# A change to a kernel

A Trainium2 kernel in raw Bass. Each change is traced through the code before it is run; then its result is given, and at the end why.

## The inputs

From the reference program:

~~~python
kernel_name = 'mk_flamingo_gated_d1_seqx_r4_1e13eb'
~~~

The reference program's inputs, by name, type and shape:

~~~text
x: float32 [2, 1024, 256]
ctx_1024: float32 [2, 77, 256]
g_xattn: float32 [1]
g_ffn: float32 [1]
L0_xattn_Wq: float32 [256, 512]
L0_xattn_Wk: float32 [256, 512]
L0_xattn_Wv: float32 [256, 512]
L0_xattn_Wo: float32 [512, 256]
L0_xattn_bo: float32 [256]
L0_ffn_w1: float32 [1024, 256]
L0_ffn_b1: float32 [1024]
L0_ffn_w2: float32 [256, 1024]
L0_ffn_b2: float32 [256]
~~~

## The kernel

This version passes the check below. Parts that the changes do not touch are left out, as marked.

~~~python
from contextlib import ExitStack
import concourse.bass as bass
from concourse import mybir
ALU = mybir.AluOpType
ACT = mybir.ActivationFunctionType
AX = mybir.AxisListType
F32 = mybir.dt.float32
BF16 = mybir.dt.bfloat16
F32R = mybir.dt.float32r
I8 = mybir.dt.int8
P = 128
B, N, D = 2, 1024, 256
M = 77
H, HD = 8, 64
INNER = H * HD
F = 1024
DK = D // P
PAIRS = H // 2
HALF = H // 2 * M
HM = H * M
MP = 2 * M
MW = 80
VW = 2 * MW
HMP = H * MW
MC = HMP // P
FC = F // P
TB = N // P
TILES = B * TB
TP = TILES // 2
SCALE = float(HD) ** -0.5
EPS = 1e-5
AQ, WQ = 16.0, 64.0
WARM = 7
FIRST_OF = tuple(range(0, TILES, 2))
K_LAST = TILES - 4
HEAD0 = 1
WIN = 32
assert HEAD0 + M <= MW and HMP % P == 0 and VW % WIN == 0 and P % WIN == 0
PARTS = ((0, 0), (0, 1), (1, 0))
def flamingo_kernel(nc, x, ctx_in, g_xattn, g_ffn, wq, wk, wv, wo, bo, w1, b1, w2, b2, out):
    x_v = x.rearrange("b (p t) d -> p b t d", p=P)
    out_v = out.rearrange("b (p t) d -> p b t d", p=P)
    with ExitStack() as stack:
        def sb(name, shape, dt=F32):
            return stack.enter_context(nc.sbuf_tensor(name, shape, dt))
        def ps(name, shape):
            return stack.enter_context(nc.psum_tensor(name, shape, F32))
        def sem(name):
            return stack.enter_context(nc.semaphore(name))
# ... lines 50 to 52 left out
        wk_sb = sb("wk_sb", [P, DK, INNER])
        wv_sb = sb("wv_sb", [P, DK, INNER])
# ... lines 55 to 61 left out
        ident = sb("ident", [P, P])
        ident_b = sb("ident_b", [P, P], BF16)
        mhalf = sb("mhalf", [P, 4])
        ctxT = sb("ctxT", [P, DK, MP])
        wqT = sb("wqT", [P, PAIRS, D])
        kT = sb("kT", [P, PAIRS, MP])
        vz = sb("vz", [P, B, PAIRS, VW])
        a_sb = sb("a_sb", [P, 2, B, DK, HM], F32R)
        u_sb = sb("u_sb", [P, 2, B * MC, D], F32R)
        full = sb("full", [P, HM])
        w1q = sb("w1q", [P, FC, D], I8)
        w2q = sb("w2q", [P, DK, F], I8)
        w1T = sb("w1T", [P, DK, F], BF16)
# ... lines 75 to 84 left out
        xn = sb("xn", [P, 2, D])
# ... lines 86 to 100 left out
        sc_ps = ps("sc_ps", [P, 2, 512])
        tr_ps = ps("tr_ps", [P, 1024])
        h_ps = ps("h_ps", [P, 2, 512])
        of_ps = ps("of_ps", [P, 2, 512])
# ... lines 105 to 110 left out
        tr_banks = tr_ps[:, :].rearrange("p (a m) -> p a m", a=2)
# ... lines 112 to 115 left out
        def yT_of(T):
            return yT_last[T] if T in yT_last else yT_ps
        def ffn_of(T):
            return ffn_last[T] if T in ffn_last else ffn_ps
        def head_blocks(z, j, q):
            at = q * (z.shape[3] // 2) + (HEAD0 if z.shape[3] == VW else 0)
            return z[HD * q:HD * q + HD, :, 2 * j:2 * j + 2, at:at + M].rearrange("p b c m -> p c b m")
        def probs_v(T):
            return probs[:, T % 2, :].rearrange("p (h m) -> p h m", m=MW)[:, :, HEAD0:HEAD0 + M]
        def pair_bank(j, q):
            return tr_ps[HD * q:HD * q + HD, 512 * j:512 * j + 2 * MP].rearrange("p (c b m) -> p c b m", c=2, b=B)
        a_banks = {(0, 0): sc_ps[:, :, 0:HALF], (0, 1): of_ps[:, :, 0:HALF],
                   (1, 0): h_ps[:, :, 0:HALF], (1, 1): h_ps[:, :, 0:HALF]}
        def a_of(b, c, part):
            return a_sb[:, part, b, c, :].rearrange("p (a m) -> p a m", a=2)
        def u_of(b, n, part):
            return u_sb[:, part, MC * b + 2 * n:MC * b + min(2 * n + 2, MC), :].rearrange("p c n -> p (c n)")
        u_banks = {(0, 0): h_ps[:, 0, :], (0, 1): h_ps[:, 1, :], (0, 2): ffn_ps,
# ... lines 134 to 136 left out
        wk_in, wq_in, wv_in, wo_in, w1_in, w2_in = (sem(n) for n in (
            "wk_in", "wq_in", "wv_in", "wo_in", "w1_in", "w2_in"))
# ... lines 139 to 142 left out
        k_psum, k_ready = sem("k_psum"), sem("k_ready")
        wqT_psum, wqT_ready = sem("wqT_psum"), sem("wqT_ready")
        a_psum, a_high, a_ready = sem("a_psum"), sem("a_high"), sem("a_ready")
        v_psum, v01_ready, v23_ready = sem("v_psum"), sem("v01_ready"), sem("v23_ready")
        u_psum, u_high, u_ready = sem("u_psum"), sem("u_high"), sem("u_ready")
        tg_ready, bo_high, bo_rows = sem("tg_ready"), sem("bo_high"), sem("bo_rows")
        w1_rounded, w2_rounded, wT_psum, w1T_ready, w2T_ready = (sem(n) for n in (
            "w1_rounded", "w2_rounded", "wT_psum", "w1T_ready", "w2T_ready"))
        b1_step, b1_ready, b2_step, b2_ready = sem("b1_step"), sem("b1_ready"), sem("b2_step"), sem("b2_ready")
        st1_done, mv1_ready, ve1_ready, rstd1_ready = (sem(n) for n in (
            "st1_done", "mv1_ready", "ve1_ready", "rstd1_ready"))
        copied, copied_low = sem("copied"), sem("copied_low")
        xn_first, xn_ready, xT_psum, xT_high, xT_ready = sem("xn_first"), sem("xn_ready"), sem("xT_psum"), sem("xT_high"), sem("xT_ready")
        scores_ready, max_ready, centered, exp_done = sem("scores_ready"), sem("max_ready"), sem("centered"), sem("exp_done")
        den_ready, rden_ready, probs_ready = sem("den_ready"), sem("rden_ready"), sem("probs_ready")
# ... lines 158 to 167 left out
        def live(T):
            return 0 <= T < TILES
# ... lines 170 to 199 left out
        def _(pool):
# ... lines 201 to 207 left out
            def rstd_first(first, end):
                t = slice(first, end)
                pool.wait_ge(mv1_ready, end)
                if first == 0:
                    pool.wait_ge(consts, 2)
                nc.gpsimd.tensor_scalar(ve1[:, t], mv1[:, t, 1], EPS, 1.0, ALU.add, ALU.mult).then_inc(ve1_ready, 1)
                pool.wait_ge(ve1_ready, len([T for T in FIRST_OF if T <= first]))
                nc.gpsimd.tensor_tensor(rstd1[:, t], ve1[:, t], mhalf[:, 0:end - first], ALU.pow).then_inc(rstd1_ready, end - first)
            def softmax_scale(T):
                pool.wait_ge(rden_ready, T + 1)
                nc.gpsimd.tensor_tensor(probs_v(T), probs_v(T), rden[:, T % 2, :].unsqueeze(2).to_broadcast([P, H, M]),
                                        ALU.mult).then_inc(probs_ready, 1)
            def normalise_second(T):
                i = T % 2
                pool.wait_ge(mv2_ready, T + 1)
                nc.gpsimd.tensor_scalar(ve2[:, i, :], mv2[:, i, 1:2], EPS, 1.0 / (AQ * AQ), ALU.add, ALU.mult).then_inc(ve2_ready, 1)
                nc.gpsimd.tensor_scalar(nm2[:, i, :], mv2[:, i, 0:1], -1.0, 1.0, ALU.mult, ALU.mult).then_inc(ve2_ready, 1)
                pool.wait_ge(ve2_ready, 2 * T + 2)
                nc.gpsimd.tensor_tensor(rstd2[:, i, :], ve2[:, i, :], mhalf[:, 0:1], ALU.pow).then_inc(rstd2_ready, 1)
                pool.wait_ge(rstd2_ready, T + 1)
                if T >= 2:
                    pool.wait_ge(yT_psum, T - 1)
                nc.gpsimd.tensor_scalar(yq[:, i, :], x_sb[:, T, :], nm2[:, i, 0:1], rstd2[:, i, 0:1],
                                        ALU.add, ALU.mult).then_inc(yq_ready, 1)
            def a_low(c, n):
                pool.wait_ge(copied, n)
                nc.gpsimd.tensor_tensor(a_sb[:, 1, 1, c, :], full[:, :], a_sb[:, 0, 1, c, :].bitcast(F32),
                                        ALU.subtract).then_inc(copied_low, 1)
            def u_low(n):
                pool.wait_ge(copied, 3)
                nc.gpsimd.tensor_tensor(u_of(1, n, 1), full[:, 0:2 * D], u_of(1, n, 0).bitcast(F32),
                                        ALU.subtract).then_inc(copied_low, 1)
            def bias_rows():
                pool.wait_ge(bo_in, 16)
                pool.wait_ge(u_ready, 1)
                nc.gpsimd.tensor_copy(u_sb[0:1, 0, 0, :], bo_sb[:, :]).then_inc(bo_high, 1)
                pool.wait_ge(bo_high, 1)
                nc.gpsimd.tensor_tensor(u_sb[0:1, 1, 0, :], bo_sb[:, :], u_sb[0:1, 0, 0, :].bitcast(F32),
                                        ALU.subtract).then_inc(bo_rows, 1)
            def bias_rows_again():
                pool.wait_ge(bo_rows, 1)
                pool.wait_ge(u_ready, 4)
                nc.gpsimd.tensor_copy(u_sb[0:1, :, MC, :], u_sb[0:1, :, 0, :].bitcast(F32)).then_inc(bo_rows, 1)
            def hidden_widen(k, n):
                p, half = k // 2, k % 2
                pool.wait_ge(hid_rounded, 2 * k + 1 + n if k <= K_LAST else K_LAST + k + 2)
                c = 4 * half + 2 * n
                nc.gpsimd.tensor_copy(hid[:, p, c:c + 2, :, :].rearrange("p c i r -> p (c i r)"),
                                      hid_q[:, (2 * k + n) % 4, :]).then_inc(hid_ready, 1)
            def hidden_bias():
                pool.wait_ge(b1_in, 16)
                nc.gpsimd.tensor_scalar(b1q[:, :], b1_sb[:, :], WQ, 1.0, ALU.mult, ALU.mult).then_inc(b1_step, 1)
                pool.wait_ge(b1_step, 1)
                nc.gpsimd.tensor_scalar(b1z[:, :], b1q[:, :], AQ / WQ, 1.0, ALU.mult, ALU.mult).then_inc(b1_ready, 1)
            def output_bias():
                pool.wait_ge(b2_in, 16)
                nc.gpsimd.tensor_scalar(b2q[:, :], b2_sb[:, :], WQ, 1.0, ALU.mult, ALU.mult).then_inc(b2_step, 1)
                pool.wait_ge(b2_step, 1)
                pool.wait_ge(tg_ready, 1)
                nc.gpsimd.tensor_scalar(b2_gated[:, :], b2q[:, :], 1.0 / WQ, tg[:, 1:2], ALU.mult, ALU.mult).then_inc(b2_ready, 1)
            def add_bias(T):
                if T == 0:
                    pool.wait_ge(b2_ready, 1)
                pool.wait_ge(yq_ready, T + 1)
                nc.gpsimd.tensor_tensor(x_sb[:, T, :], x_sb[:, T, :], b2_gated[:, :], ALU.add).then_inc(bias_added, 1)
            rstd_first(0, 2)
            rstd_first(2, 4)
            rstd_first(4, 6)
            softmax_scale(0)
            bias_rows()
            hidden_bias()
            output_bias()
            for s in range(TILES):
                if live(s - 1):
                    normalise_second(s - 1)
                if live(s + 1):
                    softmax_scale(s + 1)
                if s in (0, 1):
                    a_low(s, s + 1)
                if s % 2 == 1 and 3 <= s < TILES - 4:
                    rstd_first(s + 3, s + 5)
                if s == 3:
                    u_low(1)
                if s == 5:
                    bias_rows_again()
                if s >= 4:
# ... lines 294 to 303 left out
        def _(act):
            def xT_copy(T):
                act.wait_ge(xT_psum, T + 1)
                nc.scalar.copy(xT[:, T % 2, 0, :, :].rearrange("p c n -> p (c n)"), xT_ps).then_inc(xT_high, 1)
            def minus_centred(T):
                act.wait_ge(mv1_ready, T + 1)
                act.wait_ge(xT_psum, T - 1)
                nc.scalar.activation(xn[:, T % 2, :], x_sb[:, T, :], ACT.Identity, bias=mv1[:, T, 0:1],
                                     scale=-1.0).then_inc(xn_ready, 1)
            def exponentials(T):
                act.wait_ge(rstd1_ready, T + 1)
                act.wait_ge(centered, T + 1)
                nc.scalar.activation(probs_v(T), probs_v(T), ACT.Exp, scale=rstd1[:, T:T + 1]).then_inc(exp_done, 1)
            def a_copy(b, c):
                act.wait_ge(a_psum, DK * b + c + 1)
                nc.scalar.copy(a_of(b, c, 0), a_banks[b, c]).then_inc(a_high, 1)
            def u_copy(b, n):
                act.wait_ge(u_psum, 3 * b + n + 1)
                nc.scalar.copy(u_of(b, n, 0), u_banks[b, n]).then_inc(u_high, 1)
            def pT_copy(T):
                act.wait_ge(pT_psum, T + 1)
                nc.scalar.copy(pT[:, T % 2, 0, :], pT_ps).then_inc(pT_high, 1)
            def hidden_round(k, n):
                p, half = k // 2, k % 2
                act.wait_ge(hid_psum, 2 * k + n + 1)
                if k == K_LAST + 2:
                    act.wait_ge(hid_ready_dve, 1)
                elif k == K_LAST + 3:
                    act.wait_ge(hid_ready, 2 * K_LAST + 1)
                elif k >= 2:
                    act.wait_ge(hid_ready, 2 * k + n - 3)
# ... lines 335 to 339 left out
            def rowsT_second(T):
                act.wait_ge(yT_psum, T + 1)
                nc.scalar.copy(x2T[:, T // 2, :, T % 2, :],
                               yT_of(T).bitcast(I8).rearrange("p (r c) -> p c r", c=DK)).then_inc(x2T_ready, 1)
            def round_weights(w_in, w_sb, w_q, done):
                act.wait_ge(w_in, 16)
                src, dst = w_sb[:, :, :].rearrange("p a b -> p (a b)"), w_q[:, :, :].rearrange("p a b -> p (a b)")
                for h in range(2):
                    nc.scalar.activation(dst[:, 1024 * h:1024 * h + 1024], src[:, 1024 * h:1024 * h + 1024], ACT.Copy,
                                         scale=WQ).then_inc(done, 1)
            def w1T_copy():
                act.wait_ge(wT_psum, 1)
                src = wT_ps.bitcast(I8).rearrange("p (n c) -> p c n", c=DK)
                for c in range(DK):
                    nc.scalar.activation(w1T[:, c, :], src[:, c, :], ACT.Copy, scale=1 / WQ).then_inc(w1T_ready, 1)
            def w2T_copy():
# ... lines 356 to 358 left out
                for e in range(2):
                    nc.scalar.activation(dst[:, e, :, :], src[:, e, :, :], ACT.Copy, scale=1 / (WQ * AQ)).then_inc(w2T_ready, 1)
            act.dma_start(ctx_sb[:, 1, :], ctx_in[1, :, :]).then_inc(ctx_in_sb, 16)
            act.wait_ge(ctxT_psum, 1)
            nc.scalar.copy(ctxT[:, :, :].rearrange("p c n -> p (c n)"), sc_ps[:, 0, 0:DK * MP]).then_inc(ctxT_ready, 1)
            for j in range(2):
                act.wait_ge(k_psum, j + 1)
                nc.scalar.copy(kT[:, 2 * j:2 * j + 2, :].rearrange("p c m -> p (c m)"),
                               tr_ps[:, 512 * j:512 * j + 2 * MP]).then_inc(k_ready, 1)
            for j in range(2):
                act.wait_ge(wqT_psum, j + 1)
                nc.scalar.activation(wqT[:, 2 * j:2 * j + 2, :].rearrange("p c n -> p (c n)"), h_ps[:, j, :], ACT.Copy,
                                     scale=-SCALE).then_inc(wqT_ready, 1)
            a_copy(0, 0)
            a_copy(0, 1)
            act.wait_ge(xT_psum, 2)
            nc.scalar.copy(xT[:, :, 0, :, :].rearrange("p i c n -> p i (c n)"),
                           h_ps[:, 0, :].rearrange("p (i n) -> p i n", i=2)).then_inc(xT_high, 2)
            act.wait_ge(vz_zero, 1)
            act.wait_ge(v_psum, 1)
            for q in range(2):
                nc.scalar.copy(head_blocks(vz, 0, q), pair_bank(0, q)).then_inc(v01_ready, 1)
            minus_centred(2)
            minus_centred(3)
            act.wait_ge(v_psum, 2)
            for q in range(2):
                nc.scalar.copy(head_blocks(vz, 1, q), pair_bank(0, q)).then_inc(v23_ready, 1)
            xT_copy(2)
            exponentials(0)
            minus_centred(4)
            act.wait_ge(g_in, 32)
            nc.scalar.activation(tg[:, :], g_sb[:, :], ACT.Tanh).then_inc(tg_ready, 1)
            u_copy(0, 0)
            u_copy(0, 1)
            u_copy(0, 2)
            for s in range(TILES):
                if s == 0:
                    pT_copy(0)
                    xT_copy(3)
                if live(s + 1):
                    exponentials(s + 1)
                if s > 0:
                    pT_copy(s)
                if live(s + 3) and s > 0:
                    xT_copy(s + 3)
                if live(s + 4) and s > 0:
                    minus_centred(s + 4)
                if s == 0:
                    a_copy(1, 0)
                    nc.scalar.copy(full[:, :].rearrange("p (a m) -> p a m", a=2), a_banks[1, 0]).then_inc(copied, 1)
                    round_weights(w1_in, w1_sb, w1q, w1_rounded)
                if s == 1:
                    a_copy(1, 1)
                    act.wait_ge(copied_low, 1)
                    nc.scalar.copy(full[:, :].rearrange("p (a m) -> p a m", a=2), a_banks[1, 1]).then_inc(copied, 1)
                    w1T_copy()
                if s == 3:
                    u_copy(1, 0)
                    u_copy(1, 1)
                    act.wait_ge(copied_low, 2)
                    nc.scalar.copy(full[:, 0:2 * D], u_banks[1, 1]).then_inc(copied, 1)
                    u_copy(1, 2)
                if s == 4:
                    act.wait_ge(b1_ready, 1)
                if s >= 4:
                    hidden_round(s - 4, 0)
# ... lines 425 to 440 left out
        def _(dve):
# ... lines 442 to 447 left out
            def stats_first(first, end):
                dve.wait_ge(x_in[min(first, TB) // 2], 16)
                for T in range(first, end):
                    nc.vector.bn_stats(st1[:, T, :], x_sb[:, T, :]).then_inc(st1_done, 1)
                for T in range(first, end):
                    dve.wait_ge(st1_done, T + 1)
                    nc.vector.bn_aggr(mv1[:, T, :], st1[:, T, :]).then_inc(mv1_ready, 1)
            def center(T):
                i = T % 2
                dve.wait_ge(scores_ready, T + 1)
                nc.vector.tensor_reduce(mx[:, i, :].rearrange("p (a h) -> p a h", a=2), sc_v, AX.X,
                                        ALU.max).then_inc(max_ready, 1)
                dve.wait_ge(max_ready, T + 1)
                if T >= 2:
                    dve.wait_ge(pT_psum, T - 1)
                nc.vector.tensor_tensor(probs_v(T).rearrange("p (h a) m -> p a h m", a=2), sc_v,
                                        mx[:, i, :].rearrange("p (a h) -> p a h", a=2).unsqueeze(3)
                                        .to_broadcast([P, 2, H // 2, M]), ALU.subtract).then_inc(centered, 1)
            def denominators(T):
                i = T % 2
                dve.wait_ge(exp_done, T + 1)
                nc.vector.tensor_reduce(den[:, i, :], probs_v(T), AX.X,
                                        ALU.add).then_inc(den_ready, 1)
                dve.wait_ge(den_ready, T + 1)
                nc.vector.reciprocal(rden[:, i, :], den[:, i, :]).then_inc(rden_ready, 1)
            def a_low(b, c):
                dve.wait_ge(a_high, DK * b + c + 1)
                nc.vector.tensor_tensor(a_of(b, c, 1), a_banks[b, c], a_of(b, c, 0).bitcast(F32), ALU.subtract).then_inc(a_ready, 1)
            def u_low(b, n):
                dve.wait_ge(u_high, 3 * b + n + 1)
                nc.vector.tensor_tensor(u_of(b, n, 1), u_banks[b, n], u_of(b, n, 0).bitcast(F32), ALU.subtract).then_inc(u_ready, 1)
            def rowsT_low(T):
                i = T % 2
                dve.wait_ge(xT_high, T + 1)
                nc.vector.tensor_tensor(xT[:, i, 1, :, :].rearrange("p c n -> p (c n)"), xT_ps,
                                        xT[:, i, 0, :, :].rearrange("p c n -> p (c n)").bitcast(F32),
                                        ALU.subtract).then_inc(xT_ready, 1)
            def probsT_low(T):
                dve.wait_ge(pT_high, T + 1)
                if live(T + 3):
                    dve.wait_ge(xT_high, T + 4)
                nc.vector.tensor_tensor(pT[:, T % 2, 1, :], pT_ps, pT[:, T % 2, 0, :].bitcast(F32),
                                        ALU.subtract).then_inc(pT_low, 1)
            def residual(T):
                dve.wait_ge(attn_psum, T + 1)
                nc.vector.scalar_tensor_tensor(out=x_sb[:, T, :], in0=attn_ps, scalar=tg[:, 0:1], in1=x_sb[:, T, :],
                                               op0=ALU.mult, op1=ALU.add).then_inc(x1_ready, 1)
            def stats_second(T):
                dve.wait_ge(x1_ready, T + 1)
                nc.vector.bn_stats(st2[:, T % 2, :], x_sb[:, T, :]).then_inc(st2_done, 1)
                dve.wait_ge(st2_done, T + 1)
                nc.vector.bn_aggr(mv2[:, T % 2, :], st2[:, T % 2, :]).then_inc(mv2_ready, 1)
            def result(T):
                dve.wait_ge(bias_added, T + 1)
                dve.wait_ge(ffn_psum, T + 1)
                nc.vector.scalar_tensor_tensor(out=x_sb[:, T, :], in0=ffn_of(T), scalar=tg[:, 1:2], in1=x_sb[:, T, :],
                                               op0=ALU.mult, op1=ALU.add).then_inc(result_ready, 1)
# ... lines 505 to 515 left out
            def hidden_widen(k, n):
                if k == K_LAST:
                    dve.wait_ge(hid_rounded, 2 * k + n + 1)
                else:
                    dve.wait_ge(hid_rounded_dve, k - K_LAST)
                c = 4 * (k % 2) + 2 * n
                nc.vector.tensor_copy(hid[:, k // 2, c:c + 2, :, :].rearrange("p c i r -> p (c i r)"),
                                      hid_q[:, (2 * k + n) % 4, :]).then_inc(hid_ready_dve, 1)
            stats_first(0, 2)
            for T in range(2):
                dve.wait_ge(mv1_ready, T + 1)
                nc.vector.tensor_scalar(xn[:, T, :], x_sb[:, T, :], mv1[:, T, 0:1], -1.0, ALU.subtract,
                                        ALU.mult).then_inc(xn_first, 1)
            a_low(0, 0)
            a_low(0, 1)
            dve.wait_ge(xT_high, 2)
            nc.vector.tensor_tensor(xT[:, :, 1, :, :].rearrange("p i c n -> p i (c n)"),
                                    h_ps[:, 0, :].rearrange("p (i n) -> p i n", i=2),
                                    xT[:, :, 0, :, :].rearrange("p i c n -> p i (c n)").bitcast(F32),
                                    ALU.subtract).then_inc(xT_ready, 2)
            stats_first(2, 4)
            center(0)
            stats_first(4, 6)
            rowsT_low(2)
            denominators(0)
            center(1)
            u_low(0, 0)
            u_low(0, 1)
            u_low(0, 2)
            dve.wait_ge(tg_ready, 1)
            for s in range(TILES):
                if live(s - 1):
                    residual(s - 1)
                    stats_second(s - 1)
                if live(s + 1) and s > 0:
                    denominators(s + 1)
                probsT_low(s)
                if live(s + 3):
                    rowsT_low(s + 3)
                if s == 0:
                    denominators(1)
                if s in (3, 4):
                    u_low(1, 2 * (s - 3))
                if live(s - 6):
                    result(s - 6)
                if 1 <= s and live(s + 5):
# ... lines 562 to 580 left out
        def _(pe):
            def warm_up(cols):
                nc.tensor.matmul(of_ps[:, 1, 0:cols], nc.const_aps.tensor(1.0, [P, P], BF16),
                                 nc.const_aps.tensor(1.0, [P, cols], BF16), start=True, stop=True)
            def keysT(w, done, pairs, bank):
                for j in pairs:
                    at = 512 * bank + MP * (j % 2)
                    for c in range(DK):
                        ins = nc.tensor.matmul(tr_ps[:, at:at + MP], w[:, c, P * j:P * j + P], ctxT[:, c, :],
                                               start=(c == 0), stop=(c == DK - 1))
                ins.then_inc(done, 1)
            def score_weights(b, c, pairs):
                for j in pairs:
                    for q in range(2):
                        rows = slice(HD * q, HD * q + HD)
                        ins = nc.tensor.matmul(a_banks[b, c][:, q, M * j:M * j + M], wqT[rows, j, P * c:P * c + P],
                                               kT[rows, j, M * b:M * b + M], start=True, stop=True, tile_position=(HD * q, 0))
                if PAIRS - 1 in pairs:
                    ins.then_inc(a_psum, 1)
            def output_weights(b):
                for g in range(HMP // WIN):
                    j, col = g // (VW // WIN), WIN * (g % (VW // WIN))
                    c, row = g // (P // WIN), WIN * (g % (P // WIN))
                    if (b, j, col) == (0, 2, 0):
                        pe.wait_ge(v23_ready, 2)
                    dst = u_banks[b, c // 2][:, D * (c % 2):D * (c % 2) + D]
                    ins = nc.tensor.matmul(dst[row:row + WIN, :], vz[:, b, j, col:col + WIN], wo_sb[:, j, :],
                                           start=True, stop=True, tile_position=(0, row))
                    if row + WIN == P and (c % 2 == 1 or c == MC - 1):
                        ins.then_inc(u_psum, 1)
            def probsT_read(T):
                pe.wait_ge(pT_low, T + 1)
            def rowsT(T):
                pe.wait_ge(xn_ready, T - 1)
                pe.wait_ge(xT_ready, T)
                if T >= 4:
                    probsT_read(T - 4)
                for c in range(DK):
                    ins = nc.tensor.transpose(xT_ps[:, P * c:P * c + P], xn[:, T % 2, P * c:P * c + P], ident[:, :])
                ins.then_inc(xT_psum, 1)
            def scores(T):
                pe.wait_ge(xT_high, T + 1)
                if T >= 1:
                    pe.wait_ge(centered, T)
                if T == TB:
                    pe.wait_ge(copied_low, DK)
                for p, q in PARTS:
                    if q == 1 and T == 0:
                        pe.wait_ge(a_ready, 2)
                    if p == 1:
                        pe.wait_ge(xT_ready, T + 1)
                    for c in range(DK):
                        for a in range(2):
                            first, last = (c, p, q) == (0, *PARTS[0]), (c, p, q) == (DK - 1, *PARTS[-1])
                            ins = nc.tensor.matmul(sc_ps[:, a, 0:HALF], xT[:, T % 2, p, c, :],
                                                   a_sb[:, q, T // TB, c, HALF * a:HALF * a + HALF], start=first, stop=last)
                ins.then_inc(scores_ready, 1)
            def probsT(T):
                pe.wait_ge(probs_ready, T + 1)
                if T > 0:
                    probsT_read(T - 1)
                else:
                    pe.wait_ge(pad_set, 6)
                pe.wait_ge(xT_ready, min(T + 3, TILES))
                for c in range(MC):
                    ins = nc.tensor.transpose(pT_ps[:, P * c:P * c + P], probs[:, T % 2, P * c:P * c + P], ident[:, :])
                ins.then_inc(pT_psum, 1)
            def attend(T):
# ... lines 649 to 653 left out
                if T == 0:
                    pe.wait_ge(u_ready, 3)
                    pe.wait_ge(bo_rows, 1)
                if T == TB:
                    pe.wait_ge(u_ready, 5)
                    pe.wait_ge(bo_rows, 2)
                    pe.wait_ge(copied_low, DK + 1)
                for p, q in PARTS:
                    if p == 1:
                        pe.wait_ge(pT_low, T + 1)
# ... lines 664 to 668 left out
            def quantisedT(T):
                pe.wait_ge(yq_ready, T + 1)
                pe.wait_ge(x1_ready, min(T + 2, TILES))
                ins = nc.tensor.transpose(yT_of(T).bitcast(BF16), yq[:, T % 2, :].bitcast(BF16), ident_b[:, :])
                ins.then_inc(yT_psum, 1)
            def hidden(k):
                p, half = k // 2, k % 2
                pe.wait_ge(x2T_ready, 2 * p + 2)
                if k == 0:
                    pe.wait_ge(w1T_ready, 2)
                    pe.wait_ge(u_ready, 4)
                    pe.wait_ge(copied, 3)
                for n in range(2):
                    if k > K_LAST + 1:
                        pe.wait_ge(*((hid_rounded, K_LAST + k + 1) if n == 0 else (hid_rounded_dve, k - K_LAST - 1)))
                    elif k > 0:
                        pe.wait_ge(hid_rounded, 2 * k + n - 1)
                    for c in range(2):
                        chunk = 4 * half + 2 * n + c
                        for d in range(DK):
                            ins = nc.tensor.matmul(h_ps[:, n, D * c:D * c + D], w1T[:, d, P * chunk:P * chunk + P],
                                                   x2T[:, p, d, :, :].rearrange("p i r -> p (i r)"),
                                                   start=(d == 0), stop=(d == DK - 1))
                    ins.then_inc(hid_psum, 1)
# ... lines 693 to 705 left out
            def ffn_out(T):
                if T == 0:
                    pe.wait_ge(w2T_ready, 2)
                elif T not in ffn_last:
                    pe.wait_ge(result_ready, T)
                ffn_half(T, 0)
                ffn_half(T, 1)
            def weights1T():
                pe.wait_ge(w1_rounded, 2)
                pe.wait_ge(u_ready, 3)
                pe.wait_ge(consts, 1)
                for n in range(FC):
                    ins = nc.tensor.transpose(wT_ps.bitcast(BF16)[:, P * n:P * n + P], w1q[:, n, :].bitcast(BF16), ident_b[:, :])
                ins.then_inc(wT_psum, 1)
            def weights2T():
                pe.wait_ge(w2_rounded, 2)
                pe.wait_ge(u_ready, 5)
                for q in range(4):
                    for o in range(DK):
                        n = DK * q + o
                        ins = nc.tensor.transpose(wT_ps.bitcast(BF16)[:, P * n:P * n + P],
                                                  w2q[:, o, D * q:D * q + D].bitcast(BF16), ident_b[:, :])
                ins.then_inc(wT_psum, 1)
# ... lines 729 to 738 left out
            warm_up(256)
            pe.wait_ge(wk_in, 16)
            pe.wait_ge(ctxT_ready, 1)
            keysT(wk_sb, k_psum, (0, 1), 0)
            keysT(wk_sb, k_psum, (2, 3), 1)
            pe.wait_ge(wq_in, 16)
            for j in range(PAIRS):
                for c in range(DK):
# ... lines 747 to 750 left out
            for j in range(2):
                pe.wait_ge(wqT_ready, j + 1)
                pe.wait_ge(k_ready, j + 1)
                for c in range(DK):
                    score_weights(0, c, (2 * j, 2 * j + 1))
            for T in range(2):
                pe.wait_ge(xn_first, T + 1)
                for c in range(DK):
                    ins = nc.tensor.transpose(h_ps[:, 0, D * T + P * c:D * T + P * c + P], xn[:, T, P * c:P * c + P], ident[:, :])
                ins.then_inc(xT_psum, 1)
            pe.wait_ge(wv_in, 16)
            keysT(wv_sb, v_psum, (0, 1), 0)
            pe.wait_ge(a_high, 2)
            pe.wait_ge(a_ready, 1)
            scores(0)
            pe.wait_ge(v01_ready, 2)
            keysT(wv_sb, v_psum, (2, 3), 0)
            rowsT(2)
            scores(1)
            pe.wait_ge(wo_in, 16)
            output_weights(0)
            for s in range(TILES):
                if live(s + 3):
                    rowsT(s + 3)
                probsT(s)
                if s == 1:
                    weights1T()
                    pe.wait_ge(copied, 1)
                    score_weights(1, 1, range(PAIRS))
                if s == 3:
                    pe.wait_ge(copied, 2)
                    pe.wait_ge(w1T_ready, 2)
                    output_weights(1)
                if s >= 4:
                    hidden(s - 4)
                if s == 5:
# ... lines 787 to 790 left out
                    ffn_out(s - 6)
                if live(s + 2):
                    scores(s + 2)
                if s == 0:
                    pe.wait_ge(u_ready, 2)
                    score_weights(1, 0, range(PAIRS))
                attend(s)
            hidden(K_LAST)
            quantisedT(TILES - 2)
# ... lines 800 to 813 left out
_INS = ['x', 'ctx_1024', 'g_xattn', 'g_ffn', 'L0_xattn_Wq', 'L0_xattn_Wk', 'L0_xattn_Wv', 'L0_xattn_Wo', 'L0_xattn_bo',
        'L0_ffn_w1', 'L0_ffn_b1', 'L0_ffn_w2', 'L0_ffn_b2']
_OUTS = [((2, 1024, 256), 'float32')]
def kernel(**inputs):
# ... lines 818 to 823 left out
    for name in _INS:
        a = _np.ascontiguousarray(inputs[name])
        arrays[f"in_{name}_dram"] = a
        args.append(nc.dram_tensor(f"in_{name}_dram", a.shape, _mybir.dt.from_np(a.dtype), kind="ExternalInput").ap())
    for i, (shape, dtype) in enumerate(_OUTS):
        dt = _mybir.dt.from_np(_np.dtype(dtype))
        args.append(nc.dram_tensor(f"out_{i}_dram", shape, dt, kind="ExternalOutput").ap())
# ... lines 831 to 835 left out
~~~

## The check

Each version is built for the chip and then run in the instruction-level simulator with its race detector on. The run must end, and the outputs must be finite and agree with the reference within bounds. A version can fail by a data race, a semaphore race, a deadlock, NaN or inf, wrong values, a read of memory that it has not written, or a refusal by the build. The simulator fills memory that was never written with NaN and refuses most reads of bytes that still belong to an earlier tile.

## Change 1, to the kernel above

~~~diff
--- before.py
+++ after.py
@@ -68,7 +68,8 @@
         vz = sb("vz", [P, B, PAIRS, VW])
         a_sb = sb("a_sb", [P, 2, B, DK, HM], F32R)
         u_sb = sb("u_sb", [P, 2, B * MC, D], F32R)
-        full = sb("full", [P, HM])
+        a1_whole = sb("a1_whole", [P, DK, HM])
+        u1_whole = sb("u1_whole", [P, 2, 2 * D])
         w1q = sb("w1q", [P, FC, D], I8)
         w2q = sb("w2q", [P, DK, F], I8)
         w1T = sb("w1T", [P, DK, F], BF16)
@@ -122,12 +123,15 @@
             return z[HD * q:HD * q + HD, :, 2 * j:2 * j + 2, at:at + M].rearrange("p b c m -> p c b m")
         def probs_v(T):
             return probs[:, T % 2, :].rearrange("p (h m) -> p h m", m=MW)[:, :, HEAD0:HEAD0 + M]
+        v_banks = of_ps[:, 1, 0:2 * MP], tr_ps[:, 0:2 * MP]
         def pair_bank(j, q):
-            return tr_ps[HD * q:HD * q + HD, 512 * j:512 * j + 2 * MP].rearrange("p (c b m) -> p c b m", c=2, b=B)
-        a_banks = {(0, 0): sc_ps[:, :, 0:HALF], (0, 1): of_ps[:, :, 0:HALF],
-                   (1, 0): h_ps[:, :, 0:HALF], (1, 1): h_ps[:, :, 0:HALF]}
-        def a_of(b, c, part):
-            return a_sb[:, part, b, c, :].rearrange("p (a m) -> p a m", a=2)
+            return v_banks[j][HD * q:HD * q + HD, :].rearrange("p (c b m) -> p c b m", c=2, b=B)
+        a_banks = {(0, 0): of_ps, (1, 0): sc_ps, (0, 1): tr_banks, (1, 1): h_ps}
+        def a_psum_of(c, half, b):
+            return a_banks[c, half][:, :, 0:2 * MP].rearrange("p q (j b m) -> p q j b m", j=2, b=B)[:, :, :, b, :]
+        def a_part(a, half):
+            return a.rearrange("p (q j m) -> p q j m", q=2, m=M)[:, :, 2 * half:2 * half + 2, :]
+        a_units = ((0, 0), (1, 0), (0, 1), (1, 1))
         def u_of(b, n, part):
             return u_sb[:, part, MC * b + 2 * n:MC * b + min(2 * n + 2, MC), :].rearrange("p c n -> p (c n)")
         u_banks = {(0, 0): h_ps[:, 0, :], (0, 1): h_ps[:, 1, :], (0, 2): ffn_ps,
@@ -143,6 +147,8 @@
         k_psum, k_ready = sem("k_psum"), sem("k_ready")
         wqT_psum, wqT_ready = sem("wqT_psum"), sem("wqT_ready")
         a_psum, a_high, a_ready = sem("a_psum"), sem("a_high"), sem("a_ready")
+        a1_copied, a1_high, a1_low = sem("a1_copied"), sem("a1_high"), sem("a1_low")
+        u1_copied, u1_low = sem("u1_copied"), sem("u1_low")
         v_psum, v01_ready, v23_ready = sem("v_psum"), sem("v01_ready"), sem("v23_ready")
         u_psum, u_high, u_ready = sem("u_psum"), sem("u_high"), sem("u_ready")
         tg_ready, bo_high, bo_rows = sem("tg_ready"), sem("bo_high"), sem("bo_rows")
@@ -151,7 +157,6 @@
         b1_step, b1_ready, b2_step, b2_ready = sem("b1_step"), sem("b1_ready"), sem("b2_step"), sem("b2_ready")
         st1_done, mv1_ready, ve1_ready, rstd1_ready = (sem(n) for n in (
             "st1_done", "mv1_ready", "ve1_ready", "rstd1_ready"))
-        copied, copied_low = sem("copied"), sem("copied_low")
         xn_first, xn_ready, xT_psum, xT_high, xT_ready = sem("xn_first"), sem("xn_ready"), sem("xT_psum"), sem("xT_high"), sem("xT_ready")
         scores_ready, max_ready, centered, exp_done = sem("scores_ready"), sem("max_ready"), sem("centered"), sem("exp_done")
         den_ready, rden_ready, probs_ready = sem("den_ready"), sem("rden_ready"), sem("probs_ready")
@@ -229,14 +234,17 @@
                     pool.wait_ge(yT_psum, T - 1)
                 nc.gpsimd.tensor_scalar(yq[:, i, :], x_sb[:, T, :], nm2[:, i, 0:1], rstd2[:, i, 0:1],
                                         ALU.add, ALU.mult).then_inc(yq_ready, 1)
-            def a_low(c, n):
-                pool.wait_ge(copied, n)
-                nc.gpsimd.tensor_tensor(a_sb[:, 1, 1, c, :], full[:, :], a_sb[:, 0, 1, c, :].bitcast(F32),
-                                        ALU.subtract).then_inc(copied_low, 1)
+            def a1_parts(c):
+                pool.wait_ge(a1_copied, 3 + c)
+                nc.gpsimd.tensor_copy(a_sb[:, 0, 1, c, :], a1_whole[:, c, :]).then_inc(a1_high, 1)
+                pool.wait_ge(a1_high, c + 1)
+                nc.gpsimd.tensor_tensor(a_sb[:, 1, 1, c, :], a1_whole[:, c, :], a_sb[:, 0, 1, c, :].bitcast(F32),
+                                        ALU.subtract).then_inc(a1_low, 1)
             def u_low(n):
-                pool.wait_ge(copied, 3)
-                nc.gpsimd.tensor_tensor(u_of(1, n, 1), full[:, 0:2 * D], u_of(1, n, 0).bitcast(F32),
-                                        ALU.subtract).then_inc(copied_low, 1)
+                pool.wait_ge(u_high, 4 + n)
+                pool.wait_ge(u1_copied, n + 1)
+                nc.gpsimd.tensor_tensor(u_of(1, n, 1), u1_whole[:, n, :], u_of(1, n, 0).bitcast(F32),
+                                        ALU.subtract).then_inc(u1_low, 1)
             def bias_rows():
                 pool.wait_ge(bo_in, 16)
                 pool.wait_ge(u_ready, 1)
@@ -246,7 +254,7 @@
                                         ALU.subtract).then_inc(bo_rows, 1)
             def bias_rows_again():
                 pool.wait_ge(bo_rows, 1)
-                pool.wait_ge(u_ready, 4)
+                pool.wait_ge(u1_low, 1)
                 nc.gpsimd.tensor_copy(u_sb[0:1, :, MC, :], u_sb[0:1, :, 0, :].bitcast(F32)).then_inc(bo_rows, 1)
             def hidden_widen(k, n):
                 p, half = k // 2, k % 2
@@ -271,6 +279,7 @@
                 pool.wait_ge(yq_ready, T + 1)
                 nc.gpsimd.tensor_tensor(x_sb[:, T, :], x_sb[:, T, :], b2_gated[:, :], ALU.add).then_inc(bias_added, 1)
             rstd_first(0, 2)
+            a1_parts(0)
             rstd_first(2, 4)
             rstd_first(4, 6)
             softmax_scale(0)
@@ -282,12 +291,12 @@
                     normalise_second(s - 1)
                 if live(s + 1):
                     softmax_scale(s + 1)
-                if s in (0, 1):
-                    a_low(s, s + 1)
+                if s == 0:
+                    a1_parts(1)
                 if s % 2 == 1 and 3 <= s < TILES - 4:
                     rstd_first(s + 3, s + 5)
-                if s == 3:
-                    u_low(1)
+                if s in (2, 3):
+                    u_low(s - 2)
                 if s == 5:
                     bias_rows_again()
                 if s >= 4:
@@ -314,9 +323,19 @@
                 act.wait_ge(rstd1_ready, T + 1)
                 act.wait_ge(centered, T + 1)
                 nc.scalar.activation(probs_v(T), probs_v(T), ACT.Exp, scale=rstd1[:, T:T + 1]).then_inc(exp_done, 1)
-            def a_copy(b, c):
-                act.wait_ge(a_psum, DK * b + c + 1)
-                nc.scalar.copy(a_of(b, c, 0), a_banks[b, c]).then_inc(a_high, 1)
+            def a_copy(n):
+                c, half = a_units[n]
+                act.wait_ge(a_psum, n + 1)
+                nc.scalar.copy(a_part(a_sb[:, 0, 0, c, :], half), a_psum_of(c, half, 0)).then_inc(a_high, 1)
+            def a1_copy(n):
+                c, half = a_units[n]
+                act.wait_ge(a_psum, n + 1)
+                if half == 1:
+                    act.wait_ge(a_ready, n + 1)
+                nc.scalar.copy(a_part(a1_whole[:, c, :], half), a_psum_of(c, half, 1)).then_inc(a1_copied, 1)
+            def u1_copy(n):
+                act.wait_ge(u_psum, 4 + n)
+                nc.scalar.copy(u1_whole[:, n, :], u_banks[1, n]).then_inc(u1_copied, 1)
             def u_copy(b, n):
                 act.wait_ge(u_psum, 3 * b + n + 1)
                 nc.scalar.copy(u_of(b, n, 0), u_banks[b, n]).then_inc(u_high, 1)
@@ -369,11 +388,17 @@
                 act.wait_ge(wqT_psum, j + 1)
                 nc.scalar.activation(wqT[:, 2 * j:2 * j + 2, :].rearrange("p c n -> p (c n)"), h_ps[:, j, :], ACT.Copy,
                                      scale=-SCALE).then_inc(wqT_ready, 1)
-            a_copy(0, 0)
-            a_copy(0, 1)
+            a_copy(0)
+            a1_copy(0)
+            a_copy(1)
+            a1_copy(1)
+            a_copy(2)
+            a_copy(3)
             act.wait_ge(xT_psum, 2)
             nc.scalar.copy(xT[:, :, 0, :, :].rearrange("p i c n -> p i (c n)"),
-                           h_ps[:, 0, :].rearrange("p (i n) -> p i n", i=2)).then_inc(xT_high, 2)
+                           of_ps[:, 0, :].rearrange("p (i n) -> p i n", i=2)).then_inc(xT_high, 2)
+            a1_copy(2)
+            a1_copy(3)
             act.wait_ge(vz_zero, 1)
             act.wait_ge(v_psum, 1)
             for q in range(2):
@@ -382,41 +407,31 @@
             minus_centred(3)
             act.wait_ge(v_psum, 2)
             for q in range(2):
-                nc.scalar.copy(head_blocks(vz, 1, q), pair_bank(0, q)).then_inc(v23_ready, 1)
+                nc.scalar.copy(head_blocks(vz, 1, q), pair_bank(1, q)).then_inc(v23_ready, 1)
+            exponentials(0)
             xT_copy(2)
-            exponentials(0)
+            u_copy(0, 0)
+            u_copy(0, 1)
+            u_copy(0, 2)
             minus_centred(4)
             act.wait_ge(g_in, 32)
             nc.scalar.activation(tg[:, :], g_sb[:, :], ACT.Tanh).then_inc(tg_ready, 1)
-            u_copy(0, 0)
-            u_copy(0, 1)
-            u_copy(0, 2)
             for s in range(TILES):
-                if s == 0:
-                    pT_copy(0)
-                    xT_copy(3)
                 if live(s + 1):
                     exponentials(s + 1)
-                if s > 0:
-                    pT_copy(s)
-                if live(s + 3) and s > 0:
+                pT_copy(s)
+                if live(s + 3):
                     xT_copy(s + 3)
                 if live(s + 4) and s > 0:
                     minus_centred(s + 4)
                 if s == 0:
-                    a_copy(1, 0)
-                    nc.scalar.copy(full[:, :].rearrange("p (a m) -> p a m", a=2), a_banks[1, 0]).then_inc(copied, 1)
                     round_weights(w1_in, w1_sb, w1q, w1_rounded)
                 if s == 1:
-                    a_copy(1, 1)
-                    act.wait_ge(copied_low, 1)
-                    nc.scalar.copy(full[:, :].rearrange("p (a m) -> p a m", a=2), a_banks[1, 1]).then_inc(copied, 1)
                     w1T_copy()
+                if s in (1, 2):
+                    u_copy(1, s - 1)
+                    u1_copy(s - 1)
                 if s == 3:
-                    u_copy(1, 0)
-                    u_copy(1, 1)
-                    act.wait_ge(copied_low, 2)
-                    nc.scalar.copy(full[:, 0:2 * D], u_banks[1, 1]).then_inc(copied, 1)
                     u_copy(1, 2)
                 if s == 4:
                     act.wait_ge(b1_ready, 1)
@@ -470,9 +485,13 @@
                                         ALU.add).then_inc(den_ready, 1)
                 dve.wait_ge(den_ready, T + 1)
                 nc.vector.reciprocal(rden[:, i, :], den[:, i, :]).then_inc(rden_ready, 1)
-            def a_low(b, c):
-                dve.wait_ge(a_high, DK * b + c + 1)
-                nc.vector.tensor_tensor(a_of(b, c, 1), a_banks[b, c], a_of(b, c, 0).bitcast(F32), ALU.subtract).then_inc(a_ready, 1)
+            def a_low(n):
+                c, half = a_units[n]
+                dve.wait_ge(a_high, n + 1)
+                if half == 0:
+                    dve.wait_ge(a1_copied, n + 1)
+                nc.vector.tensor_tensor(a_part(a_sb[:, 1, 0, c, :], half), a_psum_of(c, half, 0),
+                                        a_part(a_sb[:, 0, 0, c, :], half).bitcast(F32), ALU.subtract).then_inc(a_ready, 1)
             def u_low(b, n):
                 dve.wait_ge(u_high, 3 * b + n + 1)
                 nc.vector.tensor_tensor(u_of(b, n, 1), u_banks[b, n], u_of(b, n, 0).bitcast(F32), ALU.subtract).then_inc(u_ready, 1)
@@ -526,11 +545,11 @@
                 dve.wait_ge(mv1_ready, T + 1)
                 nc.vector.tensor_scalar(xn[:, T, :], x_sb[:, T, :], mv1[:, T, 0:1], -1.0, ALU.subtract,
                                         ALU.mult).then_inc(xn_first, 1)
-            a_low(0, 0)
-            a_low(0, 1)
+            for n in range(len(a_units)):
+                a_low(n)
             dve.wait_ge(xT_high, 2)
             nc.vector.tensor_tensor(xT[:, :, 1, :, :].rearrange("p i c n -> p i (c n)"),
-                                    h_ps[:, 0, :].rearrange("p (i n) -> p i n", i=2),
+                                    of_ps[:, 0, :].rearrange("p (i n) -> p i n", i=2),
                                     xT[:, :, 0, :, :].rearrange("p i c n -> p i (c n)").bitcast(F32),
                                     ALU.subtract).then_inc(xT_ready, 2)
             stats_first(2, 4)
@@ -538,24 +557,22 @@
             stats_first(4, 6)
             rowsT_low(2)
             denominators(0)
-            center(1)
             u_low(0, 0)
             u_low(0, 1)
+            center(1)
             u_low(0, 2)
             dve.wait_ge(tg_ready, 1)
             for s in range(TILES):
                 if live(s - 1):
                     residual(s - 1)
                     stats_second(s - 1)
-                if live(s + 1) and s > 0:
+                if live(s + 1):
                     denominators(s + 1)
                 probsT_low(s)
                 if live(s + 3):
                     rowsT_low(s + 3)
-                if s == 0:
-                    denominators(1)
-                if s in (3, 4):
-                    u_low(1, 2 * (s - 3))
+                if s == 4:
+                    u_low(1, 2)
                 if live(s - 6):
                     result(s - 6)
                 if 1 <= s and live(s + 5):
@@ -584,21 +601,20 @@
                                  nc.const_aps.tensor(1.0, [P, cols], BF16), start=True, stop=True)
             def keysT(w, done, pairs, bank):
                 for j in pairs:
-                    at = 512 * bank + MP * (j % 2)
+                    at = MP * (j % 2)
                     for c in range(DK):
-                        ins = nc.tensor.matmul(tr_ps[:, at:at + MP], w[:, c, P * j:P * j + P], ctxT[:, c, :],
+                        ins = nc.tensor.matmul(bank[:, at:at + MP], w[:, c, P * j:P * j + P], ctxT[:, c, :],
                                                start=(c == 0), stop=(c == DK - 1))
                 ins.then_inc(done, 1)
-            def score_weights(b, c, pairs):
-                for j in pairs:
+            def score_weights(c, half):
+                for j in range(2 * half, 2 * half + 2):
                     for q in range(2):
-                        rows = slice(HD * q, HD * q + HD)
-                        ins = nc.tensor.matmul(a_banks[b, c][:, q, M * j:M * j + M], wqT[rows, j, P * c:P * c + P],
-                                               kT[rows, j, M * b:M * b + M], start=True, stop=True, tile_position=(HD * q, 0))
-                if PAIRS - 1 in pairs:
-                    ins.then_inc(a_psum, 1)
-            def output_weights(b):
-                for g in range(HMP // WIN):
+                        rows, at = slice(HD * q, HD * q + HD), MP * (j % 2)
+                        ins = nc.tensor.matmul(a_banks[c, half][:, q, at:at + MP], wqT[rows, j, P * c:P * c + P],
+                                               kT[rows, j, :], start=True, stop=True, tile_position=(HD * q, 0))
+                ins.then_inc(a_psum, 1)
+            def output_weights(b, groups):
+                for g in range(8 * groups[0], min(8 * groups[-1] + 8, HMP // WIN)):
                     j, col = g // (VW // WIN), WIN * (g % (VW // WIN))
                     c, row = g // (P // WIN), WIN * (g % (P // WIN))
                     if (b, j, col) == (0, 2, 0):
@@ -623,10 +639,11 @@
                 if T >= 1:
                     pe.wait_ge(centered, T)
                 if T == TB:
-                    pe.wait_ge(copied_low, DK)
+                    pe.wait_ge(a1_high, DK)
+                    pe.wait_ge(a1_low, DK)
                 for p, q in PARTS:
                     if q == 1 and T == 0:
-                        pe.wait_ge(a_ready, 2)
+                        pe.wait_ge(a_ready, len(a_units))
                     if p == 1:
                         pe.wait_ge(xT_ready, T + 1)
                     for c in range(DK):
@@ -655,9 +672,9 @@
                     pe.wait_ge(u_ready, 3)
                     pe.wait_ge(bo_rows, 1)
                 if T == TB:
-                    pe.wait_ge(u_ready, 5)
+                    pe.wait_ge(u_ready, 4)
+                    pe.wait_ge(u1_low, 2)
                     pe.wait_ge(bo_rows, 2)
-                    pe.wait_ge(copied_low, DK + 1)
                 for p, q in PARTS:
                     if p == 1:
                         pe.wait_ge(pT_low, T + 1)
@@ -676,8 +693,8 @@
                 pe.wait_ge(x2T_ready, 2 * p + 2)
                 if k == 0:
                     pe.wait_ge(w1T_ready, 2)
-                    pe.wait_ge(u_ready, 4)
-                    pe.wait_ge(copied, 3)
+                    pe.wait_ge(u_high, 5)
+                    pe.wait_ge(u1_copied, 2)
                 for n in range(2):
                     if k > K_LAST + 1:
                         pe.wait_ge(*((hid_rounded, K_LAST + k + 1) if n == 0 else (hid_rounded_dve, k - K_LAST - 1)))
@@ -719,7 +736,7 @@
                 ins.then_inc(wT_psum, 1)
             def weights2T():
                 pe.wait_ge(w2_rounded, 2)
-                pe.wait_ge(u_ready, 5)
+                pe.wait_ge(u_ready, 4)
                 for q in range(4):
                     for o in range(DK):
                         n = DK * q + o
@@ -739,8 +756,8 @@
             warm_up(256)
             pe.wait_ge(wk_in, 16)
             pe.wait_ge(ctxT_ready, 1)
-            keysT(wk_sb, k_psum, (0, 1), 0)
-            keysT(wk_sb, k_psum, (2, 3), 1)
+            keysT(wk_sb, k_psum, (0, 1), tr_ps[:, 0:2 * MP])
+            keysT(wk_sb, k_psum, (2, 3), tr_ps[:, 512:512 + 2 * MP])
             pe.wait_ge(wq_in, 16)
             for j in range(PAIRS):
                 for c in range(DK):
@@ -752,35 +769,38 @@
                 pe.wait_ge(wqT_ready, j + 1)
                 pe.wait_ge(k_ready, j + 1)
                 for c in range(DK):
-                    score_weights(0, c, (2 * j, 2 * j + 1))
+                    score_weights(c, j)
+            pe.wait_ge(a_ready, 1)
+            pe.wait_ge(a1_copied, 1)
             for T in range(2):
                 pe.wait_ge(xn_first, T + 1)
                 for c in range(DK):
-                    ins = nc.tensor.transpose(h_ps[:, 0, D * T + P * c:D * T + P * c + P], xn[:, T, P * c:P * c + P], ident[:, :])
+                    ins = nc.tensor.transpose(of_ps[:, 0, D * T + P * c:D * T + P * c + P], xn[:, T, P * c:P * c + P], ident[:, :])
                 ins.then_inc(xT_psum, 1)
             pe.wait_ge(wv_in, 16)
-            keysT(wv_sb, v_psum, (0, 1), 0)
-            pe.wait_ge(a_high, 2)
-            pe.wait_ge(a_ready, 1)
+            keysT(wv_sb, v_psum, (0, 1), v_banks[0])
+            pe.wait_ge(a_high, len(a_units))
+            pe.wait_ge(a_ready, 2)
+            pe.wait_ge(a1_copied, 2)
             scores(0)
+            pe.wait_ge(a1_copied, 3)
+            keysT(wv_sb, v_psum, (2, 3), v_banks[1])
+            rowsT(2)
+            pe.wait_ge(wo_in, 16)
             pe.wait_ge(v01_ready, 2)
-            keysT(wv_sb, v_psum, (2, 3), 0)
-            rowsT(2)
+            pe.wait_ge(a1_copied, 4)
+            output_weights(0, (0, 1, 2))
             scores(1)
-            pe.wait_ge(wo_in, 16)
-            output_weights(0)
             for s in range(TILES):
                 if live(s + 3):
                     rowsT(s + 3)
                 probsT(s)
                 if s == 1:
                     weights1T()
-                    pe.wait_ge(copied, 1)
-                    score_weights(1, 1, range(PAIRS))
                 if s == 3:
-                    pe.wait_ge(copied, 2)
                     pe.wait_ge(w1T_ready, 2)
-                    output_weights(1)
+                if s in (1, 2, 3):
+                    output_weights(1, (s - 1,))
                 if s >= 4:
                     hidden(s - 4)
                 if s == 5:
@@ -791,9 +811,6 @@
                     ffn_out(s - 6)
                 if live(s + 2):
                     scores(s + 2)
-                if s == 0:
-                    pe.wait_ge(u_ready, 2)
-                    score_weights(1, 0, range(PAIRS))
                 attend(s)
             hidden(K_LAST)
             quantisedT(TILES - 2)
~~~

### Trace

1. The diff in order.
   - Buffers: `full` becomes `a1_whole` and `u1_whole`.
   - Views: `v_banks`, a re-keyed `a_banks` by (c, half), `a_psum_of`, `a_part`, `a_units`.
   - Semaphores: `a1_copied`, `a1_high`, `a1_low`, `u1_copied`, `u1_low` added; `copied`, `copied_low` removed.
   - GpSimd: `a1_parts`, a two-trip `u_low`, a changed wait in `bias_rows_again`.
   - ScalarE: per-unit copies, tiles 0 and 1 read from `of_ps[:, 0]`, `exponentials(0)` before `xT_copy(2)`, `u_copy(0, *)` earlier, one order for all loop trips.
   - VectorE: four `a_low` trips, `center(1)` moved, `denominators(1)` before `probsT_low(0)`.
   - PE: `keysT` takes a bank, `score_weights` covers both batches, `output_weights` takes groups, waits changed.

2. Shapes. MP = 154, so two pairs take 308 columns of a 512-column bank. `kT[rows, j, :]` is (b m), so a PSUM row is (j b m), and `a_psum_of` picks b, leaving [p, 2, 2, 77]. `a_part` splits 616 as 2 x 4 x 77 and takes j of 2*half to 2*half+1, again [p, 2, 2, 77]. The head order stays q-major, as `scores` reads it with `HALF * a`. SBUF grows by 4928 + 4096 - 2464 = 6560 bytes; the full total cannot be formed from the printed lines.

3. Do two row tiles meet in one bank? `tile_position=(HD * q, 0)` writes index q of the two-bank buffer, so row tile 0 uses the first bank and row tile 1 the second. Every matmul has `start=True` and sums nothing later, so cleared bits do no harm.

4. Who held those banks before? `of_ps` had only PE warm-up writes. `sc_ps` was read for `ctxT`, ahead of `ctxT_ready`. Units 2 and 3 (`tr_banks`, `h_ps`) come at j = 1, after `wqT_ready` 2 and `k_ready` 2, which follow all ScalarE reads of those banks.

5. Could ScalarE and VectorE read one bank at once? The Trainium skill's PSUM page calls that a collision even for two reads.
   - Units 0 and 1: ScalarE does `a_copy(n)`, `a1_copy(n)`; VectorE waits for `a_high` n+1 and `a1_copied` n+1, so it reads last.
   - Units 2 and 3: VectorE reads after `a_high` 3 or 4; `a1_copy(n)` waits for `a_ready` 3 or 4.
   - Between them ScalarE reads the other of the two units or `of_ps[:, 0]`, other banks. Both orders are serial per bank.

6. First reuse of each bank.
   - `of_ps`: `a_ready` 1 and `a1_copied` 1 precede the transposes. ScalarE reads after `xT_psum` 2, VectorE after `xT_high` 2. The value projection goes to bank 1 of `of_ps`, while those reads are in bank 0.
   - `sc_ps`: `a_ready` 2 and `a1_copied` 2 precede `scores(0)`.
   - `tr_ps`: `a1_copied` 3 implies `a_ready` 3.
   - `h_ps`: `a1_copied` 4 implies `a_ready` 4, before `output_weights(0, ...)`.
   - `v_banks[0]`: `v01_ready` 2 precedes `output_weights`. `v_banks[1]`: `v23_ready` 2 is waited for inside it, before `probsT(0)`.

7. Does `scores(0)` have its operands? `a_high` 4 covers both halves and both c; `a_ready` 4 is waited for at q == 1. `xT_ready` rises by 2 at once for the pair.

8. Can the opening hang?
   - PE in `scores(0)` needs ScalarE's pair copy, which needs `xT_psum` 2, already issued.
   - `a1_copied` 3 needs VectorE's third `a_low`, which needs `a_high` 3.
   - `rowsT(2)` needs `minus_centred(2)`, hence `v_psum` 1 and VectorE statistics, which need no later PE work.
   - `exponentials(0)` needs `centered` 1 and `rstd1_ready`, issued before `a1_parts(0)`.
   - `center(1)` needs `scores(1)`, behind `output_weights(0)`; that needs the v copies, `wo_in` 16 and `a1_copied` 4.
   Every chain ends.

9. The pair at s = 0. ScalarE runs `exponentials(1)`, `pT_copy(0)`, `xT_copy(3)`; VectorE runs `denominators(1)`, `probsT_low(0)`, `rowsT_low(3)`. `exp_done` 2 needs `center(1)`, ahead of the loop on VectorE. `probsT_low(0)` still waits for `xT_high` 4, after both ScalarE copies. `xT_copy(3)` overwrites slot 1, last read by `scores(1)`; PE issued that before `rowsT(3)`, and matmuls complete in program order. For slot 0, `rowsT(2)` follows `scores(0)` likewise. `rowsT(4)` at s = 1 waits for `pT_low` 1 and `xT_ready` 4, the same pattern as a middle trip.

10. Batch 1 scores. `a1_parts(0)` waits for `a1_copied` 3, units (0,0) and (0,1) included; `a1_parts(1)` waits for 4. Each subtraction waits for `a1_high` c+1, so the Pool read-after-write has a semaphore. `scores(8)`, issued at s = 6, waits for `a1_high` 2 and `a1_low` 2. Nothing rewrites `a1_whole`.

11. Output weights for batch 1. There are 20 groups: trips 0..7, 8..15, 16..19, giving c = 0-1, 2-3, 4 and `u_psum` 4, 5, 6. The `u_banks` entries for b = 1 are left out. At s = 1, batch 0's reads have ended, since `weights1T` waits for `u_ready` 3. The third group stays at s = 3 behind `w1T_ready` 2. The old waits in `hidden` and `weights2T` point to `h_ps` for groups 0 and 1 and the `wT_ps` region for group 2; nothing printed contradicts this.

12. Their copies. ScalarE does `u_copy(1, 0)` then `u1_copy(0)` at s = 1, making `u_high` 4 and `u1_copied` 1; s = 2 makes 5 and 2. GpSimd waits for those counts and reads SBUF only, so its operands are legal. `hidden(0)` waits for `u_high` 5 and `u1_copied` 2, every reader of groups 0 and 1. VectorE's only batch-1 trip waits for `u_high` 6 and brings `u_ready` to 4, the count in `weights2T` and `attend(8)`. `attend(8)` also takes `u1_low` 2 and `bo_rows` 2.

13. Bias rows. `bias_rows_again` writes partition 0 of chunk MC in both parts. `u1_low` 1 implies the low part is written and, through `u_high` 4, the high part. The low subtraction has finished reading as well.

14. Removed waits: `copied` and `copied_low` guarded the reuse of `full`, which no longer exists, and the batch-1 readiness, now covered by steps 10 and 12. `attend`, `ffn_half` and the view definitions are partly left out and are not guessed at.

15. No fault follows from the printed lines. The riskiest new access is the read of `tr_banks` and `h_ps` by `a1_copy(2)` and `a1_copy(3)` next to VectorE's `a_low`; `act.wait_ge(a_ready, n + 1)` closes it, and PE's `a1_copied` 3 and 4 close the overwrite. The remaining doubt is the hidden bank layout. The forecast is a pass.

Verdict before the run: it passes the check (chance of passing: 86 in 100).

### Result

The version passed the check. It also gave the right result on a Trainium2 chip.

## Why change 1 passed

A near version failed with a data race:

~~~text
PsumBankConflict: PSUM bank conflict (core 0): DVE READ(sc_ps) and the earlier Activation READ(sc_ps) both use PSUM bank 0, partitions 0-31, and nothing orders them: the earlier instruction is Activation instruction #8 and engine DVE is only synchronized with Activation instructions through #7.
Prior Instruction I-423 : ACT TensorCopy wait:S[a_psum]>=1 out=[dt.float32@a1_whole_set:[[1232, 128], [308, 2], [1, 154]]] in=[dt.float32@sc_ps_set+77:[[1024, 128], [512, 2], [154, 2], [1, 77]]]  update:S[a1_copied]++1
[cut]
~~~

From that version to this one:

~~~diff
--- before.py
+++ after.py
@@ -127,5 +127,5 @@
         def pair_bank(j, q):
             return v_banks[j][HD * q:HD * q + HD, :].rearrange("p (c b m) -> p c b m", c=2, b=B)
-        a_banks = {(0, 0): sc_ps, (1, 0): of_ps, (0, 1): tr_banks, (1, 1): h_ps}
+        a_banks = {(0, 0): of_ps, (1, 0): sc_ps, (0, 1): tr_banks, (1, 1): h_ps}
         def a_psum_of(c, half, b):
             return a_banks[c, half][:, :, 0:2 * MP].rearrange("p q (j b m) -> p q j b m", j=2, b=B)[:, :, :, b, :]
@@ -331,4 +331,6 @@
                 c, half = a_units[n]
                 act.wait_ge(a_psum, n + 1)
+                if half == 1:
+                    act.wait_ge(a_ready, n + 1)
                 nc.scalar.copy(a_part(a1_whole[:, c, :], half), a_psum_of(c, half, 1)).then_inc(a1_copied, 1)
             def u1_copy(n):
@@ -487,4 +489,6 @@
                 c, half = a_units[n]
                 dve.wait_ge(a_high, n + 1)
+                if half == 0:
+                    dve.wait_ge(a1_copied, n + 1)
                 nc.vector.tensor_tensor(a_part(a_sb[:, 1, 0, c, :], half), a_psum_of(c, half, 0),
                                         a_part(a_sb[:, 0, 0, c, :], half).bitcast(F32), ALU.subtract).then_inc(a_ready, 1)
@@ -767,6 +771,6 @@
                 for c in range(DK):
                     score_weights(c, j)
-            pe.wait_ge(a_ready, 2)
-            pe.wait_ge(a1_copied, 2)
+            pe.wait_ge(a_ready, 1)
+            pe.wait_ge(a1_copied, 1)
             for T in range(2):
                 pe.wait_ge(xn_first, T + 1)
@@ -777,4 +781,6 @@
             keysT(wv_sb, v_psum, (0, 1), v_banks[0])
             pe.wait_ge(a_high, len(a_units))
+            pe.wait_ge(a_ready, 2)
+            pe.wait_ge(a1_copied, 2)
             scores(0)
             pe.wait_ge(a1_copied, 3)
~~~

The riskiest place is the new second ScalarE read of each score-weight bank. `a_psum_of` takes both batches from the same columns range of a bank, so ScalarE's `a1_copy(n)` and VectorE's `a_low(n)` read one bank. The Trainium skill's PSUM page states the deciding rule: two engines on the same bank and quadrant collide, reads against reads included.

The near version's message shows it. The earlier read is `a1_whole` from `sc_ps_set+77`, waiting on `S[a_psum]>=1`, which is `a1_copy(0)`, Activation #8. The other is a VectorE read of `sc_ps` known to follow only #7. That read is very likely `a_low(0)`, whose wait `a_high, n + 1` covers `a_copy(0)` alone; the message does not print its instruction.

Here `dve.wait_ge(a1_copied, n + 1)` for `half == 0` puts VectorE after both ScalarE reads. For `half == 1`, `act.wait_ge(a_ready, n + 1)` puts the second ScalarE read after VectorE. Each bank is therefore read serially. The second wait's absence was not reported separately; removing only that wait is not run.

The trace in hindsight. The forecast was right. Step 5 decided it: it named the read-against-read collision and closed all four units, with `a1_copied` at n+1 for units 0 and 1 and `a_ready` at 3 and 4 for units 2 and 3. Step 14 is incomplete: PE's old waits on `copied` also kept it from overwriting `h_ps` before ScalarE had copied it into `full`. Batch 1's score weights are now made in the opening, and `a1_copied` 4 and, in `hidden(0)`, `u1_copied` 2 cover those reads. The recounts agree: 6560 bytes of growth, 308 columns per bank, 20 groups, and `u_psum` 4, 5, 6. Step 11 rested partly on a guess, since the batch-1 entries of `u_banks` are left out, and step 14 set aside `attend` and `ffn_half`. The pass in the simulator and the right chip result show no failure from that hidden layout; they do not print it.

To carry over. When a change adds a read of a PSUM bank that another engine also reads, check for a wait between the two engines' reads on every unit, even though neither writes and their columns differ.
